# Equivariant graph network layer: edge messages, per-node sums and node update

A Trainium2 kernel in raw Bass, and a series of changes to it. Each change is traced through the code, then its result is given.

The first block computes node features `h` from `x`, ranks the edges by the block of their `src` node and scatters edge records into `rec_dram`. The second block gathers `h` rows per record, forms edge products in `Z` and multiplies them by the one-hot matrices `O` on the tensor engine, adding each group into `G`. The third block runs 25 update steps of 125 nodes with two-slot buffers: the scalar engine stages blocks and copies PSUM to SBUF, the tensor engine transposes `pairs` and sums 40 chunks in `psO`, pool and vector form pairs and products, and sync loads and stores. Counting semaphores order all of this; start-up increments such as `pe.sem_inc(u["chunks_summed"], 2)` stand for the free slots.

## The inputs

The reference program's inputs, by name, type and shape:

~~~text
x: float32 [3125, 160]
src: int32 [50000]
dst: int32 [50000]
edge_attr_4: float32 [50000, 4]
node_vec1: float32 [3125, 1]
L0_gnn_wm000: float32 [64, 1, 64]
L0_gnn_wm011: float32 [64, 1, 32]
L0_gnn_wm101: float32 [32, 1, 32]
L0_gnn_wm110: float32 [32, 1, 64]
L0_gnn_lm0: float32 [64, 64]
L0_gnn_lm1: float32 [32, 32]
L0_gnn_wu000: float32 [64, 64, 64]
L0_gnn_wu011: float32 [64, 32, 32]
L0_gnn_wu101: float32 [32, 64, 32]
L0_gnn_wu110: float32 [32, 32, 64]
L0_gnn_lu0: float32 [64, 64]
L0_gnn_lu1: float32 [32, 32]
~~~

## The kernel

This version passes the check below. Parts that the changes do not touch are left out, as marked.

~~~python
from contextlib import ExitStack
import numpy as np
import concourse.bass as bass
from concourse import mybir
def gnn_layer(nc, x, src, dst, edge_attr, wm000, wm011, wm101, wm110, lm0, lm1,
              wu000, wu011, wu101, wu110, lu0, lu1, out):
    f32, i32 = mybir.dt.float32, mybir.dt.int32
    ALU, ACT, AX = mybir.AluOpType, mybir.ActivationFunctionType, mybir.AxisListType
    N, D = x.shape
    E = src.shape[0]
    M0, M1 = lm0.shape[0], lm1.shape[0]
    V = 3 * M1
    P = 128
    NB = 25
    B = N // NB
    assert B * NB == N and B <= P and M0 + V == D
    EC = -(-E // P)
    TAIL = E - (P - 1) * EC
    assert 0 < TAIL <= EC
    SC = 17
    NSC = EC // SC
    assert NSC * SC == EC
    REC = 6
    GT = 2
    GE = GT * P
    NG = (E - NB) // GE + NB
    NSLOT = 8
    NPART = 4
    AHEAD = 3
    NT = NG * GT
    DUMP = P * NT
    NPAD = P * EC - E
    GH, GD, GR, GV = 0, D, 2 * D, 2 * D + 3 * M0
    GW = GV + M1
    HALF = GW // 2
    NCH = -(-GW // P)
    GREST = GW - (NCH - 1) * P
    MAGIC = 12582912.0
    FAN_M = M0 + M1
# ... lines 40 to 44 left out
    NC = C0 + C1
    TQ = 4
    HC = 16
    VA = M0 - 2 * HC
    NTC = NC - HC
    NQ = NTC // TQ
    assert 2 * M0 == P and NQ * TQ == NTC
    h_dram = nc.dram_tensor("h_dram", (N, D), f32, kind="Internal").ap()
    t011_dram = nc.dram_tensor("t011_dram", (NB, B, M1 * M1), f32, kind="Internal").ap()
    h0t_dram = nc.dram_tensor("h0t_dram", (NB, M0, B), f32, kind="Internal").ap()
    rec_dram = nc.dram_tensor("rec_dram", (P * NT + NPAD, REC), f32, kind="Internal").ap()
    ctx = ExitStack()
    with ctx:
        def sb(name, shape, dt=f32):
            return ctx.enter_context(nc.sbuf_tensor(name, shape, dt))
        def sem(name):
            return ctx.enter_context(nc.semaphore(name))
        hx_sb = sb("hx_sb", [B, NB, D])
        G = sb("G", [P, NB, 2, HALF])
# ... lines 64 to 68 left out
        s = {n: sem(n) for n in (
            "nodes_loaded", "edges_loaded", "attrs_loaded", "zero_sent", "weights_loaded", "edge_memset",
            "consts_made", "weights_zeroed", "weights_scaled", "v", "counts_ready", "prefix_ready",
            "rows_ready", "h_ready", "h_stored", "var_ready", "std_ready", "scatters_begun", "staged0", "staged1",
            "scattered0", "scattered1", "G_zeroed")}
        hp = {n: sem(n) for n in (
            "h_staged", "h_transposed", "h_copied", "T011_ready", "T011_staged", "T011_stored",
            "linear_ready", "linear_added", "h0T_stored")}
        n_weights, loads, n_scaled = [], [], []
        EARLY = 3 * SC
        HB = (NB + 1) // 2
        assert (NB + 1) * EARLY <= HB * EC
        ZB = -(-NT * REC // GW)
        early = ExitStack()
        def eb(name, shape, dt=f32):
            return early.enter_context(nc.sbuf_tensor(name, shape, dt))
# ... lines 85 to 109 left out
        big = early.enter_context(nc.sbuf_tensor("one_hot_blocks", [P, NB + 1, EC], f32))
        scan = early.enter_context(nc.sbuf_tensor("running_places", [P, HB, EC], f32))
        tst = scan[0:B, :, :].rearrange("p b t -> p (b t)")[:, 0:M1 * M1]
        cps_bank = early.enter_context(nc.psum_tensor("count_prefix", [P, 512], f32))
        cps = cps_bank[:, 0:2 * (NB + 1)].rearrange("p (i b) -> p i b", i=2)
        psH = early.enter_context(nc.psum_tensor("psH", [P, 512], f32))
        psL = early.enter_context(nc.psum_tensor("psL", [P, 512], f32))
        psT0 = early.enter_context(nc.psum_tensor("psT0", [P, 2, 512], f32))
        with early, nc.Block() as block:
            @block.sync
            def _(sp):
# ... lines 121 to 128 left out
                sp.dma_start(ea[P - 1:P, 0:TAIL, :], edge_attr[(P - 1) * EC:E, :].rearrange("(p t) c -> p t c", p=1)
                             ).then_inc(s["attrs_loaded"], 16)
                sp.dma_start(hx_sb[:, :, :], x.rearrange("(b p) f -> p b f", p=B)).then_inc(s["nodes_loaded"], 16)
                sp.wait_ge(s["consts_made"], 1)
                sp.dma_start(rec_dram[0:P * NT, :].rearrange("(p t) c -> p (t c)", p=P),
# ... lines 134 to 169 left out
                with sp.Fori(0, NB) as b:
# ... lines 171 to 174 left out
                    sp.dma_start(t011_dram[bass.ds(b, 1), :, :].rearrange("b p f -> p b f"), tst[:, None, :]
                                 ).then_inc(hp["T011_stored"], 16)
                sp.wait_ge(s["h_stored"], 16)
                sp.wait_ge(hp["T011_stored"], 16 * NB + 16)
                sp.wait_ge(hp["h0T_stored"], 16 * NB + 16)
            @block.gpsimd
            def _(pool):
                pool.memset(src_i[96:P, TAIL:EC], N).then_inc(s["edge_memset"], 1)
                pool.memset(dst_i[96:P, TAIL:EC], 0).then_inc(s["edge_memset"], 1)
                pool.memset(ea[96:P, TAIL:EC, :], 0.0).then_inc(s["edge_memset"], 1)
                pool.wait_ge(s["edge_memset"], 3)
                pool.memset(G[:, 0:ZB, :, :], 0.0).then_inc(s["consts_made"], 1)
                pool.memset(ones[:, :], 1.0).then_inc(s["consts_made"], 1)
                pool.memset(lower[:, :], 0.0).then_inc(s["consts_made"], 1)
                pool.memset(ident[:, :], 0.0).then_inc(s["consts_made"], 1)
                pool.wait_ge(s["consts_made"], 4)
                pool.affine_select(out=lower[:, :], in_=lower[:, :], compare_op=ALU.is_ge, fill=1.0,
# ... lines 192 to 194 left out
                pool.iota(gidx[:, :], pattern=[[1, NG]], base=0, channel_multiplier=0,
                          allow_small_or_imprecise_dtypes=True).then_inc(s["consts_made"], 1)
                pool.wait_ge(s["consts_made"], 7)
                pool.memset(Wm[:, :, :], 0.0).then_inc(s["weights_zeroed"], 1)
                pool.memset(L1[:, :], 0.0).then_inc(s["weights_zeroed"], 1)
                pool.memset(G[:, ZB:NB, :, :], 0.0).then_inc(s["G_zeroed"], 1)
                pool.wait_ge(s["zero_sent"], 16)
                def step(t, slot):
                    pool.wait_ge(s[f"staged{slot}"], 4 * (t // 2 + 1))
                    for j in range(SC):
                        pool.indirect_dma_start(rec_dram, bass.IndirectOffsetOnAxis(ap=stage_row[:, slot, j:j + 1], axis=0),
                                                stage[:, slot, j, :], None).then_inc(s[f"scattered{slot}"], 16)
# ... lines 207 to 214 left out
                for t in range(NSC // 2 * 2, NSC):
                    step(t, t % 2)
                pool.wait_ge(s["scattered0"], 16 * SC * ((NSC + 1) // 2))
                pool.wait_ge(s["scattered1"], 16 * SC * (NSC // 2))
            @block.scalar
            def _(act):
                act.wait_ge(s["attrs_loaded"], 32)
                act.wait_ge(s["edges_loaded"], 64)
                act.wait_ge(s["rows_ready"], 1)
                def step(c0, slot, value):
                    act.wait_ge(s[f"scattered{slot}"], value) if value is not None else None
                    cols = bass.ds(c0, SC)
                    act.activation(stage_row[:, slot, :], row_f[:, cols], ACT.Copy).then_inc(s[f"staged{slot}"], 1)
                    act.activation(stage[:, slot, :, 0], local[:, cols], ACT.Copy).then_inc(s[f"staged{slot}"], 1)
                    act.activation(stage[:, slot, :, 1].bitcast(i32), dst_i[:, cols], ACT.Copy
                                   ).then_inc(s[f"staged{slot}"], 1)
                    act.activation(stage[:, slot, :, 2:6], ea[:, cols, :], ACT.Copy).then_inc(s[f"staged{slot}"], 1)
                step(0, 0, None)
                step(SC, 1, None)
                step(2 * SC, 0, 16 * SC)
                act.wait_ge(s["rows_ready"], 2)
                step(3 * SC, 1, 16 * SC)
                act.wait_ge(s["var_ready"], 1)
                act.activation(mv[:, 3, :], mv[:, 1, :], ACT.Sqrt).then_inc(s["std_ready"], 1)
                act.wait_ge(s["weights_loaded"], 16 * n_weights[0])
                ws = s["weights_scaled"]
                n_scaled.append(0)
                def scaled(ap, c):
                    n_scaled[0] += 1
                    act.activation(ap, ap, ACT.Copy, scale=float(c)).then_inc(ws, 1)
                def scaled_rows(r0, n, c0, w, c):
                    done = 0
# ... lines 247 to 261 left out
                scaled(W101[:, :, :], 1 / np.sqrt(FAN1))
                scaled(L0[:, :], 1 / np.sqrt(M0))
                scaled(L1[:, :], 1 / np.sqrt(M1))
                with act.Fori(2, NSC // 2) as i:
                    for slot in range(2):
                        step(i * (2 * SC) + slot * SC, slot, i * (16 * SC))
                for t in range(NSC // 2 * 2, NSC):
                    step(t * SC, t % 2, 16 * SC * (t // 2))
            @block.tensor
            def _(pe):
                pe.wait_ge(s["consts_made"], 7)
                pe.wait_ge(s["counts_ready"], 1)
                pe.matmul(cps[:, 0, :], lower[:, :], cnt[:, :], start=True, stop=True)
                pe.matmul(cps[:, 1, :], ones[:, :], cnt[:, :], start=True, stop=True).then_inc(s["prefix_ready"], 1)
                pe.wait_ge(s["weights_scaled"], n_scaled[0])
                idn = ident[0:B, 0:B]
                with pe.Fori(0, NB) as b:
                    pe.wait_ge(hp["h_staged"], b + 1)
                    pe.transpose(psH[0:V, B:2 * B], hst[:, M0:D], idn)
                    pe.transpose(psH[0:M0, 0:B], hst[:, 0:M0], idn).then_inc(hp["h_transposed"], 1)
                    pe.wait_ge(hp["h_copied"], 2 * b + 2)
                    pe.wait_ge(hp["T011_staged"], b + 1)
                    for i in range(2):
                        last = pe.matmul(psT0[0:B, i, :], h0T[:, :],
                                         W011[:, i * 16:(i + 1) * 16, :].rearrange("p v w -> p (v w)"),
                                         start=True, stop=True)
                    last.then_inc(hp["T011_ready"], 1)
                    pe.wait_ge(hp["linear_added"], 2 * b + 2)
                    pe.matmul(psL[0:B, M0:D], h1T[:, :], L1[:, :], start=True, stop=True)
                    pe.matmul(psL[0:B, 0:M0], h0T[:, :], L0[:, :], start=True, stop=True
                              ).then_inc(hp["linear_ready"], 1)
            @block.vector
            def _(dve):
                n = [0]
                def link(ins):
                    n[0] += 1
                    ins.then_inc(s["v"], 1)
                    dve.wait_ge(s["v"], n[0])
                dve.wait_ge(s["edges_loaded"], 64)
                link(dve.tensor_copy(src_f[:, :], src_i[:, :]))
                link(dve.tensor_scalar(t1[:, :], src_f[:, :], 1.0 / B, 0.5 / B - 0.5, ALU.mult, ALU.add))
                link(dve.tensor_scalar(t2[:, :], t1[:, :], MAGIC, None, ALU.add))
                link(dve.tensor_scalar(blk[:, :], t2[:, :], -MAGIC, None, ALU.add))
                for b in range(NB + 1):
                    ins = dve.tensor_scalar(big[:, b, :], blk[:, :], float(b), 0.0, ALU.is_equal, ALU.add,
                                            accum_out=cnt[:, b:b + 1])
                    n[0] += 1
                    ins.then_inc(s["v"], 1)
                dve.wait_ge(s["v"], n[0])
                dve.sem_inc(s["counts_ready"], 1)
                link(dve.tensor_scalar(t1[:, :], blk[:, :], -float(B), 1.0, ALU.mult, ALU.add))
                link(dve.tensor_tensor(local[:, :], src_f[:, :], t1[:, :], ALU.add))
                dve.wait_ge(s["prefix_ready"], 1)
                ceil0, ceil1, ngr, incl, first, base = (small[:, i, :] for i in range(6))
                link(dve.tensor_scalar(ceil0, cps[:, 1, :], 1.0 / GE, 0.5 - 0.5 / GE, ALU.mult, ALU.add))
# ... lines 317 to 322 left out
                link(dve.scalar_tensor_tensor(base, first, float(GE), cps[:, 0, :], ALU.mult, ALU.add))
                def rank_columns(c0, c1, held):
                    w, cs = c1 - c0, slice(c0, c1)
                    places = scan[:, :, :].rearrange("p b t -> p (b t)")[:, 0:held * w].rearrange(
                        "p (b t) -> p b t", b=held)
                    for b0 in range(0, NB + 1, held):
                        for b in range(b0, b0 + held):
                            start = base if c0 == 0 else carry
                            ins = dve.tensor_tensor_scan(places[:, b - b0, :], big[:, b, cs], big[:, b, cs],
                                                         start[:, b:b + 1], ALU.add, ALU.bypass)
                            n[0] += 1
                            ins.then_inc(s["v"], 1)
                        dve.wait_ge(s["v"], n[0])
                        if c1 < EC:
                            link(dve.tensor_copy(carry[:, b0:b0 + held], places[:, :, w - 1]))
                        link(dve.tensor_tensor(big[:, b0:b0 + held, cs], big[:, b0:b0 + held, cs], places, ALU.mult))
                    link(dve.tensor_reduce(t2[:, cs], big[:, :, cs].rearrange("p b t -> p t b"), AX.X, ALU.add))
                    link(dve.tensor_scalar(src_f[:, cs], t2[:, cs], -1.0, None, ALU.add))
                    link(dve.tensor_scalar(t1[:, cs], src_f[:, cs], 1.0 / P, 0.5 / P - 0.5, ALU.mult, ALU.add))
                    link(dve.tensor_scalar(t2[:, cs], t1[:, cs], MAGIC, None, ALU.add))
                    link(dve.tensor_scalar(t1[:, cs], t2[:, cs], -MAGIC, None, ALU.add))
                    link(dve.scalar_tensor_tensor(t2[:, cs], t1[:, cs], -float(P), src_f[:, cs],
                                                  ALU.mult, ALU.add))
                    link(dve.scalar_tensor_tensor(row_f[:, cs], t2[:, cs], float(NT), t1[:, cs], ALU.mult, ALU.add))
                    link(dve.tensor_scalar(t1[:, cs], blk[:, cs], float(NB), None, ALU.is_equal))
                    link(dve.tensor_scalar(t2[:, cs], src_f[:, cs], float(DUMP - NG * GE), None, ALU.add))
                    link(dve.tensor_tensor(t2[:, cs], t2[:, cs], row_f[:, cs], ALU.subtract))
                    link(dve.tensor_tensor(t2[:, cs], t2[:, cs], t1[:, cs], ALU.mult))
                    link(dve.tensor_tensor(row_f[:, cs], row_f[:, cs], t2[:, cs], ALU.add))
                    dve.sem_inc(s["rows_ready"], 1)
                rank_columns(0, EARLY, NB + 1)
                rank_columns(EARLY, EC, HB)
                dve.wait_ge(s["nodes_loaded"], 16)
                xv = hx_sb[:, :, :]
                xc = big[0:B, :, :].rearrange("p b t -> p (b t)")[:, 0:NB * D].rearrange("p (b f) -> p b f", f=D)
# ... lines 358 to 366 left out
                dve.sem_inc(s["var_ready"], 1)
                dve.wait_ge(s["std_ready"], 1)
                link(dve.reciprocal(mv[:, 2, :], mv[:, 3, :]))
                link(dve.tensor_tensor(sq, xc, each(mv[:, 2, :]), ALU.mult))
                link(dve.tensor_scalar(xc, sq, 0.0, None, ALU.max))
                dve.tensor_copy(h_sb[:, :, 0:M0], xc[:, :, 0:M0]).then_inc(s["h_ready"], 1)
                dve.tensor_copy(h_sb[:, :, M0:D].rearrange("p b (k u) -> p b u k", k=3),
                                xc[:, :, M0:D].rearrange("p b (u k) -> p b u k", k=3)).then_inc(s["h_ready"], 1)
                link(dve.tensor_tensor(hx_sb[:, :, :], xv, xc, ALU.add))
                gview = big[:, :, :].rearrange("p b t -> p (b t)")[:, 0:NB * NG].rearrange("p (b g) -> p g b", b=NB)
# ... lines 377 to 381 left out
                dve.sem_inc(hp["linear_added"], 2)
                dve.wait_ge(s["h_ready"], 2)
                with dve.Fori(0, NB) as b:
                    at = bass.ds(b, 1)
                    dve.tensor_copy(hst[:, None, :], h_sb[:, at, :]).then_inc(hp["h_staged"], 1)
                    dve.wait_ge(hp["h_transposed"], b + 1)
                    dve.wait_ge(hp["h0T_stored"], b * 16 + 16)
# ... lines 389 to 400 left out
        rec = sums.enter_context(nc.sbuf_tensor("rec", [P, NSLOT, GT, REC], f32))
        Z = sums.enter_context(nc.sbuf_tensor("Z", [P, NSLOT, GT, GW], f32))
        O = sums.enter_context(nc.sbuf_tensor("O", [P, NSLOT, GT, B], f32))
        rv = sums.enter_context(nc.sbuf_tensor("rv", [P, 2, GT, 3, M1], f32))
        nodes = sums.enter_context(nc.sbuf_tensor("node_numbers", [P, B], f32))
        gp = sums.enter_context(nc.psum_tensor("G_part", [P, NPART, 2, 512], f32))
# ... lines 407 to 411 left out
        LOOPS, LEFT = divmod(NG, NSLOT)
# ... lines 413 to 420 left out
        with sums, nc.Block() as block:
            @block.sync
            def _(sp):
                def load(g, turn, slot):
                    sp.wait_ge(q["G_part_ready"], g + 1)
                    sp.dma_start(rec[:, slot, :, :], rec_rows[:, bass.ds(g * GT, GT), :]).then_inc(rec_in[slot], 16)
                groups(sp, load)
            @block.gpsimd
            def _(pool):
                pool.iota(nodes[:, :], pattern=[[1, B]], base=1, channel_multiplier=0,
                          allow_small_or_imprecise_dtypes=True).then_inc(q["numbers_made"], 1)
                def gather(g, turn, slot):
                    pool.wait_ge(q["G_part_ready"], g + 1)
                    pool.wait_ge(rec_in[slot], turn * 16 + 16)
                    pool.sem_inc(q["gathers_begun"], 1)
                    for j in range(GT):
                        pool.indirect_dma_start(
                            Z[:, slot, j, 0:D], None, h_dram,
                            bass.IndirectOffsetOnAxis(ap=rec[:, slot, j, 1:2].bitcast(i32), axis=0)
                        ).then_inc(gathered[slot], 16)
                groups(pool, gather)
            @block.scalar
            def _(act):
                def scale_rows(g, turn, slot):
                    act.wait_ge(gathered[slot], turn * (16 * GT) + 16 * GT)
                    for j in range(GT):
                        act.activation(Z[:, slot, j, GD:GD + D], Z[:, slot, j, GH:GH + D], ACT.Copy,
                                       scale=rec[:, slot, j, 5:6]).then_inc(q["edge_products"], 1)
                        for k in range(1, 3):
                            lo = GR + k * M0
                            act.activation(Z[:, slot, j, lo:lo + M0], Z[:, slot, j, GH:GH + M0], ACT.Copy,
                                           scale=rec[:, slot, j, 2 + k:3 + k]).then_inc(q["edge_products"], 1)
                groups(act, scale_rows)
            @block.tensor
            def _(pe):
                pe.sem_inc(q["G_part_ready"], NSLOT)
                def product(g, turn, slot):
                    pe.wait_ge(q["products"], 3 * g + 3)
                    pe.wait_ge(q["edge_products"], 3 * GT * g + 3 * GT)
                    pe.wait_ge(q["G_added"], g + 1)
                    for j in range(GT):
                        for i in range(2):
                            last = pe.matmul(gp[0:B, slot % NPART, i, 0:HALF], O[:, slot, j, :],
                                             Z[:, slot, j, i * HALF:(i + 1) * HALF], start=j == 0, stop=j == GT - 1)
                    last.then_inc(q["G_part_ready"], 1)
                groups(pe, product)
            @block.vector
            def _(dve):
                dve.sem_inc(q["G_added"], NPART)
                dve.wait_ge(q["numbers_made"], 1)
                def add(g, slot, at):
                    dve.wait_ge(q["G_part_ready"], g + 1 + NSLOT)
                    dve.wait_ge(q["G_added"], g + NPART)
                    dve.tensor_tensor(G[0:B, bass.ds(at, 1), :, :], G[0:B, bass.ds(at, 1), :, :],
                                      gp[0:B, slot % NPART:slot % NPART + 1, :, 0:HALF], ALU.add).then_inc(q["G_added"], 1)
                def products(g, turn, slot):
                    c = rec[:, slot, :, :]
                    zs = Z[:, slot, :, :]
                    h = slot % 2
                    dve.wait_ge(rec_in[slot], turn * 16 + 16)
                    dve.wait_ge(q["G_part_ready"], g + 1)
                    dve.tensor_tensor(O[:, slot, :, :], nodes[:, None, :].broadcast_to([P, GT, B]),
                                      c[:, :, 0:1].broadcast_to([P, GT, B]), ALU.is_equal).then_inc(q["products"], 1)
                    dve.wait_ge(gathered[slot], turn * (16 * GT) + 16 * GT)
                    dve.tensor_tensor(rv[:, h, :, :, :], zs[:, :, M0:D].rearrange("p j (k u) -> p j k u", k=3),
                                      c[:, :, 2:5].unsqueeze(3).broadcast_to([P, GT, 3, M1]), ALU.mult
                                      ).then_inc(q["rv_step"], 1)
                    dve.tensor_tensor(zs[:, :, GR:GR + M0], zs[:, :, 0:M0], c[:, :, 2:3].broadcast_to([P, GT, M0]),
                                      ALU.mult).then_inc(q["products"], 1)
                    dve.wait_ge(q["rv_step"], g + 1)
                    dve.tensor_reduce(zs[:, :, GV:GW], rv[:, h, :, :, :].rearrange("p j k u -> p j u k"), AX.X, ALU.add
                                      ).then_inc(q["products"], 1)
# ... lines 493 to 509 left out
        def ub(name, shape):
            return up.enter_context(nc.sbuf_tensor(name, shape, f32))
        Gs = ub("Gs", [B, 2, GW])
        hs = ub("hs", [B, 2, D])
        GT_ = ub("GT", [P, 2, NCH, B])
# ... lines 515 to 520 left out
        pairs = ub("pairs", [B, 2, NTC * P])
        q3 = ub("q3", [B, 3, M1 * M1])
        PT = ub("PT", [P, 2, TQ, B])
        sumT = ub("sumT", [P, 2, B])
        fold = ub("fold", [P, M0])
        prod = ub("prod", [B, 3, 2, M1, M1])
        vsum = ub("vsum", [B, 2, 3, M1])
        res = ub("res", [B, 2, D])
        psA = up.enter_context(nc.psum_tensor("psA", [P, 2, 512], f32))
        psO = up.enter_context(nc.psum_tensor("psO", [P, 2, 512], f32))
        psT = up.enter_context(nc.psum_tensor("psT", [P, 2, 512], f32))
        psP = up.enter_context(nc.psum_tensor("psP", [P, 2, 512], f32))
        u = {n: sem(n) for n in (
            "block_staged", "preparing", "prepared", "T101_ready", "T101_used", "products_by_vector",
            "products_by_pool", "vsum_ready", "pairs_by_vector", "pairs_by_pool", "pairs_by_scalar", "pool_step",
            "chunks_transposed", "chunks_copied", "chunks_summed", "res_ready", "res_stored",
            "hb_in", "loads_begun", "fold_made", "sums_copied", "out0_ready")}
        NPREP = 5
        out_v = out.rearrange("(b p) f -> p b f", p=B)
        PREP_AT = (0, 1, 2)
        T_AT = 3
        KP = 2
        stored = [sem("stored0"), sem("stored1")]
        t011_in = [sem("t011_in0"), sem("t011_in1")]
        hs_in = [sem("hs_in0"), sem("hs_in1")]
        def pipelined(eng, step):
            loops = (NB - 2) // 2
            with eng.Fori(0, loops) as i:
                for slot in range(2):
                    step(i * 2 + slot, slot, i * 2 + slot + 1)
            for b in range(2 * loops, NB):
                step(b, b % 2, b + 1 if b + 1 < NB else None)
        def from_second(eng, step):
            step(0, 0)
            loops = (NB - 2) // 2
            with eng.Fori(0, loops) as i:
                for n in range(2):
                    step(i * 2 + n + 1, 1 - n)
            for b in range(2 * loops + 1, NB):
                step(b, b % 2)
        def pairs_free(b):
            return 1 if isinstance(b, int) and b == 0 else b * NQ - NQ + 2
        def vectors(a, slot):
            return a[:, slot, M0:D].rearrange("p (k u) -> p k u", k=3)
        with up, nc.Block() as block:
            @block.scalar
            def _(act):
                act.sem_inc(u["chunks_copied"], 2)
                act.sem_inc(u["prepared"], 1)
                def stage(b, slot):
                    act.activation(Gs[:, slot, :], G[0:B, bass.ds(b, 1), :, :].rearrange("p b i f -> p (b i f)"),
                                   ACT.Copy).then_inc(u["block_staged"], 1)
                def prepare(b, slot, part):
                    act.wait_ge(u["preparing"], 3 * b + 1 + part)
                    def copy(dst, of):
                        act.activation(dst, of, ACT.Copy).then_inc(u["prepared"], 1)
                    if part == 0:
                        copy(GT_[:, slot, 0:4, :], psA[:, 0, 0:4 * B].rearrange("p (c n) -> p c n", c=4))
                        copy(GT_[0:GREST, slot, 4, :], psA[0:GREST, 1, 0:B])
                    elif part == 1:
                        copy(a_sb[:, slot, :], psA[0:B, 0, 0:D])
                        copy(a00[:, slot, :, :], psA[0:B, 0, None, 0:M0].broadcast_to([B, 2, M0]))
                    else:
                        copy(a0T[:, slot, :], psA[:, 1, 0:B])
                def pair(b, slot, r):
                    row = 2 * HC + r
                    act.activation(pairs[:, slot, r * M0:(r + 1) * M0], a_sb[:, slot, 0:M0], ACT.Copy,
                                   scale=hs[:, slot, row:row + 1]).then_inc(u["pairs_by_scalar"], 1)
                def all_pairs(b, slot, rows):
                    act.wait_ge(u["prepared"], NPREP * b + 4)
# ... lines 591 to 593 left out
                def step(b, slot, nxt):
                    for c in range(NQ):
                        act.wait_ge(u["chunks_transposed"], b * NQ + c + 1)
                        act.wait_ge(u["chunks_summed"], b * NQ + c + 1)
                        act.activation(PT[:, c % 2, :, :], psP[:, c % 2, 0:TQ * B].rearrange("p (c n) -> p c n", c=TQ),
                                       ACT.Copy).then_inc(u["chunks_copied"], 1)
                        if nxt is not None:
                            if c in PREP_AT:
                                prepare(nxt, 1 - slot, PREP_AT.index(c))
                            if c > 0:
                                all_pairs(nxt, 1 - slot, range(VA * (c - 1) // (NQ - 1), VA * c // (NQ - 1)))
                    if not isinstance(b, int) or b + 2 < NB:
                        stage(b + 2, slot)
                    act.wait_ge(u["chunks_summed"], b * NQ + NQ + 2)
                    act.activation(sumT[:, slot, :], psO[:, slot, 0:B], ACT.Copy).then_inc(u["sums_copied"], 1)
                for i in range(2):
                    half = slice(i * M0, (i + 1) * M0)
                    act.activation(fold[half, :], ident[half, half], ACT.Copy).then_inc(u["fold_made"], 1)
                stage(0, 0)
                for part in range(3):
                    prepare(0, 0, part)
# ... lines 615 to 618 left out
            def _(pe):
                pe.sem_inc(u["chunks_summed"], 2)
                idn = ident[0:B, 0:B]
                def prepare(b, slot, part):
                    if part == 0:
                        pe.wait_ge(u["block_staged"], b + 1)
                        pe.wait_ge(u["prepared"], NPREP * b + 1)
                        for c in range(4):
                            pe.transpose(psA[:, 0, c * B:(c + 1) * B], Gs[:, slot, c * P:(c + 1) * P], idn)
                        last = pe.transpose(psA[0:GREST, 1, 0:B], Gs[:, slot, 4 * P:GW], idn)
                    elif part == 1:
                        pe.wait_ge(u["prepared"], NPREP * b + 3)
                        for c in range(NCH):
                            k = P if c < NCH - 1 else GREST
                            last = pe.matmul(psA[0:B, 0, 0:D], GT_[0:k, slot, c, :], Wm[0:k, c, :],
                                             start=c == 0, stop=c == NCH - 1)
                    else:
                        pe.wait_ge(u["prepared"], NPREP * b + 5)
                        last = pe.transpose(psA[:, 1, 0:B], a00[:, slot, :, :].rearrange("p i v -> p (i v)"), idn)
                    last.then_inc(u["preparing"], 1)
                def first_products(b, slot):
                    pe.wait_ge(u["T101_used"], b + 1)
                    pe.wait_ge(u["prepared"], NPREP * b + 6)
                    for i in range(2):
                        last = pe.matmul(psT[0:B, i, :], a0T[0:M0, slot, :],
                                         W101[:, i * 16:(i + 1) * 16, :].rearrange("p u w -> p (u w)"),
                                         start=True, stop=True)
                    last.then_inc(u["T101_ready"], 1)
                def fold_sums(b, slot):
                    pe.wait_ge(u["sums_copied"], b + 1)
                    pe.matmul(psO[0:B, slot, P:P + M0], sumT[:, slot, :], fold[:, :], start=True, stop=True
                              ).then_inc(u["out0_ready"], 1)
                def step(b, slot):
                    nxt = b + 1 if not isinstance(b, int) or b + 1 < NB else None
                    pe.wait_ge(u["pairs_by_vector"], b + 1)
                    pe.wait_ge(u["pairs_by_scalar"], VA * b + VA)
                    pe.wait_ge(u["pairs_by_pool"], b + 2)
                    pe.wait_ge(u["res_ready"], 2 * b + 1)
                    chunks = iter(range(NC))
                    def sum_chunk(pairs_T, ch):
                        turn = next(chunks)
                        half = slice(turn % 2 * M0, (turn % 2 + 1) * M0)
                        return pe.matmul(psO[half, slot, 0:B], W0[:, ch, :], pairs_T,
                                         start=turn < 2, stop=turn >= NC - 2)
                    for c in range(NQ + 1):
                        if c < NQ:
                            pe.wait_ge(u["chunks_copied"], b * NQ + c + 1)
                            for m in range(TQ):
                                ch = c * TQ + m
                                last = pe.transpose(psP[:, c % 2, m * B:(m + 1) * B],
                                                    pairs[:, slot, ch * P:(ch + 1) * P], idn)
                            last.then_inc(u["chunks_transposed"], 1)
                        if nxt is not None and c in PREP_AT:
                            prepare(nxt, 1 - slot, PREP_AT.index(c))
                        if nxt is not None and c == T_AT:
                            first_products(nxt, 1 - slot)
                        for ch in range(HC * c // (NQ + 1), HC * (c + 1) // (NQ + 1)):
                            sum_chunk(pairsT[:, slot, ch, :], ch)
                        if c == 1 and (not isinstance(b, int) or b > 0):
                            fold_sums(b - 1, 1 - slot)
                        if c > 0:
                            pe.wait_ge(u["chunks_copied"], b * NQ + c + 2)
                            for m in range(TQ):
                                last = sum_chunk(PT[:, (c - 1) % 2, m, :], HC + (c - 1) * TQ + m)
                            last.then_inc(u["chunks_summed"], 1)
                for part in range(3):
                    prepare(0, 0, part)
                first_products(0, 0)
                pe.wait_ge(u["fold_made"], 2)
                from_second(pe, step)
                fold_sums(NB - 1, (NB - 1) % 2)
            @block.gpsimd
            def _(pool):
                pool.sem_inc(u["pairs_by_pool"], 1)
                def make_pairs(b, slot):
                    pool.wait_ge(u["prepared"], NPREP * b + 4)
                    pool.wait_ge(hs_in[slot], (b - slot) * 8 + 16)
                    pool.wait_ge(u["chunks_summed"], pairs_free(b))
                    pool.wait_ge(u["pairs_by_pool"], b + 1)
                    a, h = a_sb[:, slot, :], hs[:, slot, :]
                    for k in range(3):
                        lo = M0 + k * M1
                        pool.tensor_tensor(q3[:, k, :].rearrange("p (u v) -> p u v", v=M1),
                                           h[:, lo:lo + M1].unsqueeze(2).broadcast_to([B, M1, M1]),
                                           a[:, None, lo:lo + M1].broadcast_to([B, M1, M1]), ALU.mult
                                           ).then_inc(u["pool_step"], 1)
                    pool.wait_ge(u["pool_step"], 4 * b + 3)
                    pool.tensor_tensor(q3[:, 0, :], q3[:, 0, :], q3[:, 1, :], ALU.add).then_inc(u["pool_step"], 1)
                    pool.wait_ge(u["pool_step"], 4 * b + 4)
                    pool.tensor_tensor(pairs[:, slot, VA * M0:NTC * P], q3[:, 0, :], q3[:, 2, :], ALU.add
                                       ).then_inc(u["pairs_by_pool"], 1)
                def products(b, slot):
                    pool.wait_ge(t011_in[slot], (b - slot) * 8 + 16)
                    pool.wait_ge(u["vsum_ready"], b + 1)
                    pool.tensor_tensor(prod[:, 0:KP, 0, :, :], t011[:, slot, None, :, :].broadcast_to([B, KP, M1, M1]),
                                       vectors(a_sb, slot)[:, 0:KP, :].unsqueeze(3).broadcast_to([B, KP, M1, M1]),
                                       ALU.mult).then_inc(u["products_by_pool"], 1)
                def step(b, slot, nxt):
                    products(b, slot)
                    if nxt is not None:
                        make_pairs(nxt, 1 - slot)
                make_pairs(0, 0)
                pipelined(pool, step)
            @block.vector
            def _(dve):
                dve.sem_inc(u["T101_used"], 1)
                dve.sem_inc(u["res_ready"], 4)
                dve.sem_inc(u["vsum_ready"], 1)
                def make_pairs(b, slot):
                    dve.wait_ge(u["prepared"], NPREP * b + 6)
                    dve.wait_ge(u["hb_in"], b * 32 + 32)
                    dve.wait_ge(u["chunks_summed"], pairs_free(b))
                    dve.tensor_tensor(pairsT[:, slot, :, :], hb[:, :, :], a0T[:, slot, None, :].broadcast_to([P, HC, B]),
                                      ALU.mult).then_inc(u["pairs_by_vector"], 1)
                def second_products(b, slot):
                    dve.wait_ge(u["T101_ready"], b + 1)
                    dve.wait_ge(hs_in[slot], (b - slot) * 8 + 16)
                    dve.wait_ge(u["vsum_ready"], b + 1)
                    dve.tensor_tensor(
                        prod[:, :, 1, :, :],
                        psT[0:B, :, :].rearrange("p i (c w) -> p (i c) w", w=M1)[:, None, :, :].broadcast_to([B, 3, M1, M1]),
                        vectors(hs, slot).unsqueeze(3).broadcast_to([B, 3, M1, M1]), ALU.mult
                    ).then_inc(u["T101_used"], 1)
                    dve.wait_ge(t011_in[slot], (b - slot) * 8 + 16)
                    dve.tensor_tensor(prod[:, KP:3, 0, :, :], t011[:, slot, None, :, :].broadcast_to([B, 3 - KP, M1, M1]),
                                      vectors(a_sb, slot)[:, KP:3, :].unsqueeze(3).broadcast_to([B, 3 - KP, M1, M1]),
                                      ALU.mult).then_inc(u["products_by_vector"], 1)
                def vector_sums(b, slot):
                    dve.wait_ge(u["T101_used"], b + 2)
                    dve.wait_ge(u["products_by_vector"], b + 1)
                    dve.wait_ge(u["products_by_pool"], b + 1)
                    dve.tensor_reduce(vsum[:, slot, :, :], prod[:, :, :, :, :].rearrange("p k i c w -> p k w (i c)"),
                                      AX.X, ALU.add).then_inc(u["vsum_ready"], 1)
                def finish(b, slot):
                    at = bass.ds(b, 1)
                    dve.wait_ge(u["out0_ready"], b + 1)
                    dve.wait_ge(u["res_stored"], b + 1)
                    dve.wait_ge(u["vsum_ready"], b + 2)
                    dve.tensor_tensor(res[:, slot, None, 0:M0], psO[0:B, slot, None, P:P + M0], hx_sb[:, at, 0:M0], ALU.add
                                      ).then_inc(u["res_ready"], 1)
                    dve.tensor_tensor(res[:, slot, None, M0:D].rearrange("p b (u k) -> p b u k", k=3),
                                      vsum[:, slot, :, :].rearrange("p k u -> p u k")[:, None, :, :],
                                      hx_sb[:, at, M0:D].rearrange("p b (u k) -> p b u k", k=3), ALU.add
                                      ).then_inc(u["res_ready"], 1)
                def step(b, slot):
                    second_products(b, slot)
                    vector_sums(b, slot)
                    if not isinstance(b, int) or b > 0:
                        finish(b - 1, 1 - slot)
                    if not isinstance(b, int) or b + 1 < NB:
                        make_pairs(b + 1, 1 - slot)
                make_pairs(0, 0)
                from_second(dve, step)
                finish(NB - 1, (NB - 1) % 2)
            @block.sync
            def _(sp):
                sp.sem_inc(u["res_stored"], 2)
                def load_hb(b):
                    for i in range(2):
                        rows = h0t_dram[bass.ds(b, 1), i * HC:(i + 1) * HC, :].rearrange("b u n -> b (u n)")
                        sp.dma_start(hb[i * M0:(i + 1) * M0, :, :].rearrange("p u n -> p (u n)")[:, None, :],
                                     rows[None, :, :].broadcast_to([M0, 1, HC * B])).then_inc(u["hb_in"], 16)
                def load(b, slot):
                    sp.dma_start(hs[:, slot, None, :], h_dram.rearrange("(b p) f -> p b f", p=B)[:, bass.ds(b, 1), :]
                                 ).then_inc(hs_in[slot], 16)
                    sp.dma_start(t011[:, slot, :, :].rearrange("p v w -> p (v w)")[:, None, :],
                                 t011_dram[bass.ds(b, 1), :, :].rearrange("b p f -> p b f")
                                 ).then_inc(t011_in[slot], 16)
                def step(b, slot, nxt):
                    if not isinstance(b, int) or b + 2 < NB:
                        sp.wait_ge(u["pairs_by_vector"], b + 2)
                        sp.sem_inc(u["loads_begun"], 1)
                        load_hb(b + 2)
                        sp.wait_ge(u["pairs_by_scalar"], b * VA + VA)
                        sp.sem_inc(u["loads_begun"], 1)
                        sp.wait_ge(u["pairs_by_pool"], b + 2)
                        sp.sem_inc(u["loads_begun"], 1)
                        sp.wait_ge(u["T101_used"], b + 2)
                        sp.sem_inc(u["loads_begun"], 1)
                        sp.wait_ge(u["products_by_pool"], b + 1)
                        sp.wait_ge(u["products_by_vector"], b + 1)
                        sp.sem_inc(u["loads_begun"], 1)
                        load(b + 2, slot)
                    sp.wait_ge(u["res_ready"], 2 * b + 6)
                    sp.dma_start(out_v[:, bass.ds(b, 1), :], res[:, slot, None, :]).then_inc(stored[slot], 16)
                    sp.wait_ge(stored[slot], (b - slot) * 8 + 16)
                    sp.sem_inc(u["res_stored"], 1)
# ... lines 806 to 813 left out
_INS = ["x", "src", "dst", "edge_attr_4"] + ["L0_gnn_" + n for n in (
    "wm000", "wm011", "wm101", "wm110", "lm0", "lm1", "wu000", "wu011", "wu101", "wu110", "lu0", "lu1")]
def kernel(**inputs):
# ... lines 817 to 820 left out
    for name in _INS:
        a = np.ascontiguousarray(inputs[name])
        arrays[f"in_{name}"] = a
        args.append(nc.dram_tensor(f"in_{name}", a.shape, mybir.dt.from_np(a.dtype), kind="ExternalInput").ap())
    shape = arrays["in_x"].shape
    args.append(nc.dram_tensor("out", shape, mybir.dt.float32, kind="ExternalOutput").ap())
# ... lines 827 to 830 left out
~~~

## The check

Each version is built for the chip and then run in the instruction-level simulator with its race detector on. The run must end, and the outputs must be finite and agree with the reference within bounds. A version can fail by a data race (a PSUM bank conflict among them), a semaphore race, a deadlock, NaN or inf, wrong values, a read of memory that it has not written, or a refusal by the build. The simulator fills memory that was never written with NaN and refuses most reads of bytes that still belong to an earlier tile.

## Change 1, to the kernel above

~~~diff
--- before.py
+++ after.py
@@ -539,7 +539,7 @@
         out_v = out.rearrange("(b p) f -> p b f", p=B)
         PREP_AT = (0, 1, 2)
         T_AT = 3
-        KP = 2
+        KP = 1
         stored = [sem("stored0"), sem("stored1")]
         t011_in = [sem("t011_in0"), sem("t011_in1")]
         hs_in = [sem("hs_in0"), sem("hs_in1")]
@@ -651,8 +651,6 @@
                 def step(b, slot):
                     nxt = b + 1 if not isinstance(b, int) or b + 1 < NB else None
                     pe.wait_ge(u["pairs_by_vector"], b + 1)
-                    pe.wait_ge(u["pairs_by_scalar"], VA * b + VA)
-                    pe.wait_ge(u["pairs_by_pool"], b + 2)
                     pe.wait_ge(u["res_ready"], 2 * b + 1)
                     chunks = iter(range(NC))
                     def sum_chunk(pairs_T, ch):
@@ -663,6 +661,10 @@
                     for c in range(NQ + 1):
                         if c < NQ:
                             pe.wait_ge(u["chunks_copied"], b * NQ + c + 1)
+                            if 2 * TQ * c < VA:
+                                pe.wait_ge(u["pairs_by_scalar"], VA * b + 2 * TQ * (c + 1))
+                            else:
+                                pe.wait_ge(u["pairs_by_pool"], b + 2)
                             for m in range(TQ):
                                 ch = c * TQ + m
                                 last = pe.transpose(psP[:, c % 2, m * B:(m + 1) * B],
~~~

The change sets `KP` to 1 and replaces the tensor engine's waits for all of a block's `pairs` at the head of `step` with one wait per group of transposes. Two things are to be checked: whether each group's wait covers every row of `pairs` it transposes, and whether `prepare(nxt)` still runs only after all readers of the `a_sb` slot it refills are done.

Group `c` transposes 512 columns of `pairs`, which are eight rows of `M0` = 64. `VA` is 32 and `2 * TQ` is 8, so groups 0 to 3 take rows 0 to 31. The scalar engine writes these in ascending ranges, one `pairs_by_scalar` increment per row, and the Trainium skill's page "TensorE: Matmul & The Clock Gate" calls its queue strict FIFO. The threshold `VA * b + 2 * TQ * (c + 1)` therefore covers rows up to 8c + 7 of block b. Groups 4 and 5 take columns 2048 to 3071, pool's single write, counted by `b + 2` over a start of 1.

`prepare(b + 1)` refills the `a_sb` slot of block b - 1. Ahead of it `pe.wait_ge(u["pairs_by_vector"], b + 1)` needs the vector engine's `make_pairs(b)`. That call follows `vector_sums(b - 1)`, which waited for `products_by_vector` and `products_by_pool` at b, hence for both engines' `t011` products. The pair reads of block b - 1 by scalar and pool were awaited in the tensor engine's preceding step, at counts 32b and b + 1. Every reader has finished before the refill.

Verdict: it passes the check.

Result: the version passed the check.

## Change 2, on top of change 1

~~~diff
--- before.py
+++ after.py
@@ -48,7 +48,7 @@
     VA = M0 - 2 * HC
     NTC = NC - HC
     NQ = NTC // TQ
-    assert 2 * M0 == P and NQ * TQ == NTC
+    assert 2 * M0 == P and NQ * TQ == NTC and VA % (2 * TQ) == 0
     h_dram = nc.dram_tensor("h_dram", (N, D), f32, kind="Internal").ap()
     t011_dram = nc.dram_tensor("t011_dram", (NB, B, M1 * M1), f32, kind="Internal").ap()
     h0t_dram = nc.dram_tensor("h0t_dram", (NB, M0, B), f32, kind="Internal").ap()
@@ -69,15 +69,16 @@
         s = {n: sem(n) for n in (
             "nodes_loaded", "edges_loaded", "attrs_loaded", "zero_sent", "weights_loaded", "edge_memset",
             "consts_made", "weights_zeroed", "weights_scaled", "v", "counts_ready", "prefix_ready",
-            "rows_ready", "h_ready", "h_stored", "var_ready", "std_ready", "scatters_begun", "staged0", "staged1",
+            "blocks_ready", "local_begun", "rows_ready", "h_ready", "h_stored", "var_ready", "std_ready", "scatters_begun", "staged0", "staged1",
             "scattered0", "scattered1", "G_zeroed")}
         hp = {n: sem(n) for n in (
             "h_staged", "h_transposed", "h_copied", "T011_ready", "T011_staged", "T011_stored",
             "linear_ready", "linear_added", "h0T_stored")}
         n_weights, loads, n_scaled = [], [], []
-        EARLY = 3 * SC
+        EARLY = SC
+        NEXT = 4 * SC
         HB = (NB + 1) // 2
-        assert (NB + 1) * EARLY <= HB * EC
+        assert (NB + 1) * (NEXT - EARLY) <= HB * EC
         ZB = -(-NT * REC // GW)
         early = ExitStack()
         def eb(name, shape, dt=f32):
@@ -218,6 +219,8 @@
                 pool.wait_ge(s["scattered1"], 16 * SC * (NSC // 2))
             @block.scalar
             def _(act):
+                act.wait_ge(s["blocks_ready"], 1)
+                act.activation(local[:, :], blk[:, :], ACT.Copy, scale=-float(B), bias=1.0).then_inc(s["local_begun"], 1)
                 act.wait_ge(s["attrs_loaded"], 32)
                 act.wait_ge(s["edges_loaded"], 64)
                 act.wait_ge(s["rows_ready"], 1)
@@ -230,9 +233,9 @@
                                    ).then_inc(s[f"staged{slot}"], 1)
                     act.activation(stage[:, slot, :, 2:6], ea[:, cols, :], ACT.Copy).then_inc(s[f"staged{slot}"], 1)
                 step(0, 0, None)
+                act.wait_ge(s["rows_ready"], 2)
                 step(SC, 1, None)
                 step(2 * SC, 0, 16 * SC)
-                act.wait_ge(s["rows_ready"], 2)
                 step(3 * SC, 1, 16 * SC)
                 act.wait_ge(s["var_ready"], 1)
                 act.activation(mv[:, 3, :], mv[:, 1, :], ACT.Sqrt).then_inc(s["std_ready"], 1)
@@ -262,6 +265,7 @@
                 scaled(W101[:, :, :], 1 / np.sqrt(FAN1))
                 scaled(L0[:, :], 1 / np.sqrt(M0))
                 scaled(L1[:, :], 1 / np.sqrt(M1))
+                act.wait_ge(s["rows_ready"], 3)
                 with act.Fori(2, NSC // 2) as i:
                     for slot in range(2):
                         step(i * (2 * SC) + slot * SC, slot, i * (16 * SC))
@@ -302,6 +306,7 @@
                 link(dve.tensor_scalar(t1[:, :], src_f[:, :], 1.0 / B, 0.5 / B - 0.5, ALU.mult, ALU.add))
                 link(dve.tensor_scalar(t2[:, :], t1[:, :], MAGIC, None, ALU.add))
                 link(dve.tensor_scalar(blk[:, :], t2[:, :], -MAGIC, None, ALU.add))
+                dve.sem_inc(s["blocks_ready"], 1)
                 for b in range(NB + 1):
                     ins = dve.tensor_scalar(big[:, b, :], blk[:, :], float(b), 0.0, ALU.is_equal, ALU.add,
                                             accum_out=cnt[:, b:b + 1])
@@ -309,8 +314,8 @@
                     ins.then_inc(s["v"], 1)
                 dve.wait_ge(s["v"], n[0])
                 dve.sem_inc(s["counts_ready"], 1)
-                link(dve.tensor_scalar(t1[:, :], blk[:, :], -float(B), 1.0, ALU.mult, ALU.add))
-                link(dve.tensor_tensor(local[:, :], src_f[:, :], t1[:, :], ALU.add))
+                dve.wait_ge(s["local_begun"], 1)
+                link(dve.tensor_tensor(local[:, :], src_f[:, :], local[:, :], ALU.add))
                 dve.wait_ge(s["prefix_ready"], 1)
                 ceil0, ceil1, ngr, incl, first, base = (small[:, i, :] for i in range(6))
                 link(dve.tensor_scalar(ceil0, cps[:, 1, :], 1.0 / GE, 0.5 - 0.5 / GE, ALU.mult, ALU.add))
@@ -351,7 +356,8 @@
                     link(dve.tensor_tensor(row_f[:, cs], row_f[:, cs], t2[:, cs], ALU.add))
                     dve.sem_inc(s["rows_ready"], 1)
                 rank_columns(0, EARLY, NB + 1)
-                rank_columns(EARLY, EC, HB)
+                rank_columns(EARLY, NEXT, NB + 1)
+                rank_columns(NEXT, EC, HB)
                 dve.wait_ge(s["nodes_loaded"], 16)
                 xv = hx_sb[:, :, :]
                 xc = big[0:B, :, :].rearrange("p b t -> p (b t)")[:, 0:NB * D].rearrange("p (b f) -> p b f", f=D)
@@ -539,7 +545,7 @@
         out_v = out.rearrange("(b p) f -> p b f", p=B)
         PREP_AT = (0, 1, 2)
         T_AT = 3
-        KP = 1
+        VP = 16
         stored = [sem("stored0"), sem("stored1")]
         t011_in = [sem("t011_in0"), sem("t011_in1")]
         hs_in = [sem("hs_in0"), sem("hs_in1")]
@@ -712,8 +718,8 @@
                 def products(b, slot):
                     pool.wait_ge(t011_in[slot], (b - slot) * 8 + 16)
                     pool.wait_ge(u["vsum_ready"], b + 1)
-                    pool.tensor_tensor(prod[:, 0:KP, 0, :, :], t011[:, slot, None, :, :].broadcast_to([B, KP, M1, M1]),
-                                       vectors(a_sb, slot)[:, 0:KP, :].unsqueeze(3).broadcast_to([B, KP, M1, M1]),
+                    pool.tensor_tensor(prod[:, :, 0, 0:VP, :], t011[:, slot, None, 0:VP, :].broadcast_to([B, 3, VP, M1]),
+                                       vectors(a_sb, slot)[:, :, 0:VP].unsqueeze(3).broadcast_to([B, 3, VP, M1]),
                                        ALU.mult).then_inc(u["products_by_pool"], 1)
                 def step(b, slot, nxt):
                     products(b, slot)
@@ -742,8 +748,9 @@
                         vectors(hs, slot).unsqueeze(3).broadcast_to([B, 3, M1, M1]), ALU.mult
                     ).then_inc(u["T101_used"], 1)
                     dve.wait_ge(t011_in[slot], (b - slot) * 8 + 16)
-                    dve.tensor_tensor(prod[:, KP:3, 0, :, :], t011[:, slot, None, :, :].broadcast_to([B, 3 - KP, M1, M1]),
-                                      vectors(a_sb, slot)[:, KP:3, :].unsqueeze(3).broadcast_to([B, 3 - KP, M1, M1]),
+                    n = M1 - VP
+                    dve.tensor_tensor(prod[:, :, 0, VP:M1, :], t011[:, slot, None, VP:M1, :].broadcast_to([B, 3, n, M1]),
+                                      vectors(a_sb, slot)[:, :, VP:M1].unsqueeze(3).broadcast_to([B, 3, n, M1]),
                                       ALU.mult).then_inc(u["products_by_vector"], 1)
                 def vector_sums(b, slot):
                     dve.wait_ge(u["T101_used"], b + 2)
~~~

The change ranks columns in three ranges, starts `local` on the scalar engine, and splits the `t011` products between pool and vector at row `VP`. Two things are to be checked: whether each scalar `step` reads only `row_f` columns covered by the `rows_ready` count awaited before it, and whether `blocks_ready` and `local_begun` order both writes of `local` and the read of `blk`.

`SC` is 17, so `EARLY` is 17 and `NEXT` is 68. `rank_columns` adds 1 to `rows_ready` after columns 0 to 16, again after 17 to 67, and again after 68 to the end. Under count 1 the scalar engine runs `step(0, 0, None)`, which reads columns 0 to 16. Count 2 precedes the steps at 17, 34 and 51, which end at column 67. Count 3 precedes the loop, whose first column is 2 * 34 = 68. Each step reads ranked columns only, and `carry` is refreshed after both ranges that have `c1 < EC`.

The `link` on `blk` waits for its own increment of `v` before `dve.sem_inc(s["blocks_ready"], 1)`, so the activation reads a finished `blk`. `local_begun` rides on that activation, and the vector engine awaits it before its own write of `local`. Thus the scalar write comes first and the vector write second, and `rows_ready` separates the second from the staging reads. The activation waits only for `blocks_ready`, so no circle forms. At `VP` = 16, pool fills rows 0 to 15 of `prod[:, :, 0]` and the vector engine rows 16 to 31.

Verdict: it passes the check.

Result: the version passed the check.

## Change 3, on top of change 1

This one passes the check and is taken as given; later changes start from it.

~~~diff
--- before.py
+++ after.py
@@ -48,7 +48,7 @@
     VA = M0 - 2 * HC
     NTC = NC - HC
     NQ = NTC // TQ
-    assert 2 * M0 == P and NQ * TQ == NTC
+    assert 2 * M0 == P and NQ * TQ == NTC and VA % (2 * TQ) == 0
     h_dram = nc.dram_tensor("h_dram", (N, D), f32, kind="Internal").ap()
     t011_dram = nc.dram_tensor("t011_dram", (NB, B, M1 * M1), f32, kind="Internal").ap()
     h0t_dram = nc.dram_tensor("h0t_dram", (NB, M0, B), f32, kind="Internal").ap()
~~~

## Change 4, on top of change 3

~~~diff
--- before.py
+++ after.py
@@ -681,7 +681,9 @@
                         if c > 0:
                             pe.wait_ge(u["chunks_copied"], b * NQ + c + 2)
                             for m in range(TQ):
-                                last = sum_chunk(PT[:, (c - 1) % 2, m, :], HC + (c - 1) * TQ + m)
+                                ch = (c - 1) * TQ + m
+                                last = pe.matmul(psO[0:B, slot, 0:M0], PT[:, (c - 1) % 2, m, :], W0[:, HC + ch, :],
+                                                 start=False, stop=ch == NTC - 1)
                             last.then_inc(u["chunks_summed"], 1)
                 for part in range(3):
                     prepare(0, 0, part)
~~~

The change replaces `sum_chunk` for the `PT` chunks with matmuls into `psO[0:B, slot, 0:M0]` with operands exchanged, while the `pairsT` chunks still use `sum_chunk`. Two things are to be checked: whether both kinds of chunk add into one layout of `psO` that the `sumT` copy and `fold_sums` read, and whether the `start` and `stop` flags bound each accumulation group over the region it writes.

`sum_chunk` writes `psO[half, slot, 0:B]` with `W0[:, ch, :]` stationary, so the partition is the output feature, in two halves of 64, and the column is the node. The new matmuls keep `PT[:, (c - 1) % 2, m, :]` stationary and write `psO[0:B, slot, 0:M0]`, so the partition is the node and the column the feature. Both land in one bank, overlapping on partitions 0 to 124 and columns 0 to 63. The `sumT` copy takes `psO[:, slot, 0:B]`, and `fold_sums` adds partitions w and 64 + w of column n to give feature w of node n. A node n below 64 therefore receives, in feature w, the `PT` sums of feature n of node w and, where 64 + w is below 125, of node 64 + w. A node from 64 up receives no `PT` sum at all.

For the flags, turns 0 and 1 start the two halves at `c = 0`, before any `PT` matmul, so the later `start=False` matmuls add. Only 16 turns are drawn, so `turn >= NC - 2` is never true; the Trainium skill's page "PSUM — Partial Sum Buffer" says the last flag has no observable effect on hardware, and the last `PT` matmul, at `ch == NTC - 1`, still sets `stop`. The flags do no damage; the mixed layouts make features 0 to 63 wrong.

Verdict: it gives wrong values.

Result: the version gave wrong values.

~~~text
output 0 (3125, 160): relative error 7.467e-01 (under 2e-2 is asked for); farthest at (165, 32): -35.14617919921875 for 4.725959777832031
~~~
